# A change to a kernel

A Trainium2 kernel in raw Bass. Each change is traced through the code before it is run; then its result is given, and at the end why.

## The inputs

The reference program's inputs, by name, type and shape:

~~~text
x: float32 [6250, 96]
src: int32 [200000]
dst: int32 [200000]
edge_attr_96: float32 [200000, 96]
L0_gnn_W_edge: float32 [96, 96]
L0_gnn_b_edge: float32 [96]
L0_gnn_eps: float32 []
L0_gnn_W1: float32 [96, 96]
L0_gnn_b1: float32 [96]
L0_gnn_W2: float32 [96, 96]
L0_gnn_b2: float32 [96]
L1_gnn_W: float32 [96, 96]
L1_gnn_b: float32 [96]
~~~

## The kernel

This version passes the check below. Parts that the changes do not touch are left out, as marked.

~~~python
from contextlib import ExitStack
import math
import numpy as np
import concourse.bass as bass
from concourse import mybir
F32 = mybir.dt.float32
F16 = mybir.dt.float16
I16 = mybir.dt.int16
I32 = mybir.dt.int32
ALU = mybir.AluOpType
ACT = mybir.ActivationFunctionType
AX = mybir.AxisListType
P = 128
N = 6250
E = 200000
D = 96
NP = 125
NJ = N // NP
LN_EPS = 1e-5
MSG_EPS = 1e-7
T = 8
CE = T * P
T_END = -(-E // P) % T
NS = 4
RS = 8
IS = 16
NC = -(-E // (CE * NS)) * NS
HC = NC // 2
WIN = 128
WIN_LOG2 = 7
WN = 8
WC = WN * NJ
NB = -(-N // P)
BW = P // WN
BU = 6
FEAT = 5760
NE = 4
HIGH_ON_ACT = (2, 4)
NW2 = 2
NWIN = NB * BW
NPAD = NB * P - 1
NW = NPAD + 1 + WIN
MAXWIN = NW // WIN + 1
NT = NC * T
QT = -(-NT // P)
SC = 12
NSTEP = NC * SC
assert NSTEP > NT + NWIN - 1
GS = 3
GC = SC // GS
CB = 4
PW = 2
NPAIR = NWIN // PW
PB = CB // PW
OB = 4
SB = 392
assert NPAIR == SB and NPAIR % OB == 0
MW = 20
assert MW >= SC + GC + 2
MS = 5
LO_SCALE = 2048.0
P_SCALE = 0.25
COUNT_MAX = 2048.0
JG = 5
NG = NJ // JG
UC = 250
UP = UC // NJ
HB = 4
TH = T // 2
TL = T - 1
NU = 5
UN = NJ // NU
AU = 7
EVEN = NP // 16 * 16
def gnn_kernel(nc, x, src, dst, tile_src, tile_dst, edge_t, w_edge_t, b_edge, eps,
               w1_t, b1, w2_t, b2, wg, bg, out):
    table0 = nc.dram_tensor("table0", (N, D), F32, kind="Internal").ap()
    table1 = nc.dram_tensor("table1", (N, 2 * D), F32, kind="Internal").ap()
    residual = nc.dram_tensor("residual", (N, D), F32, kind="Internal").ap()
    counts = nc.dram_tensor("counts", (P, NWIN, WC), F16, kind="Internal").ap()
    with ExitStack() as ctx:
        def sb(name, shape, dt=F32):
            return ctx.enter_context(nc.sbuf_tensor(name, shape, dt))
        def sem(name):
            return ctx.enter_context(nc.semaphore(name))
        xs = sb("xs", [NP, NJ, D])
        features_buf = sb("features_buf", [P, NJ * D])
        hs = features_buf[0:NP, :].rearrange("p (j d) -> p j d", d=D)
        planes = sb("planes", [P, 2 * NW])
        acc = planes[0:D, :].rearrange("f (a n) -> f a n", a=2)
        zone = sb("zone", [P, NS * CE + SC * WC // 2])
        rows_buf = sb("rows_buf", [P, BW * WC])
        onehot = sb("onehot", [P, 2, T, WIN])
        onehot_x = sb("onehot_x", [P, T, WIN])
        index = sb("index", [P, IS, T], I32)
        dstf = sb("dstf", [P, NC * T])
        first_bc = sb("first_bc", [P, NC])
        rel_x = sb("rel_x", [P, T])
        win_step = sb("win_step", [P, MAXWIN])
        iota_w = sb("iota_w", [P, WIN])
        iota_c = sb("iota_c", [P, WC], I16)
        ident = sb("ident", [P, P])
        upper = sb("upper", [P, P])
        ones = sb("ones", [P, P])
        ones16 = sb("ones16", [P, P], F16)
        zeros = sb("zeros", [P, WC])
        iota_i = sb("iota_i", [P, P], I32)
        iota_d = sb("iota_d", [P, P], I32)
        iota_ti = sb("iota_ti", [P, QT], I32)
        iota_t = sb("iota_t", [P, QT])
        step_i = sb("step_i", [P, MAXWIN], I32)
        span = sb("span", [P, 2, NC])
        ends = sb("ends", [HC, 2, 2])
        dspan = sb("dspan", [HC, 2])
        ispan = sb("ispan", [HC, 2], I32)
        more_i = sb("more_i", [HC, 2], I32)
        more = sb("more", [HC, 2])
        diag = sb("diag", [HC, 2, HC])
        meta = sb("meta", [1, NC, MW], I32)
        tail = sb("tail", [1, NC + 1, 3], I32)
        ready = sb("ready", [1, NPAIR], I32)
        tstat = sb("tstat", [P, 3, QT])
        tstat_i = sb("tstat_i", [P, 3, QT], I32)
        tile_win = sb("tile_win", [P, 3, QT])
        disorder = sb("disorder", [P, QT])
        bad = sb("bad", [P, 4])
        good = sb("good", [P, 3])
        reach = sb("reach", [P, QT])
        last_win = sb("last_win", [P, QT])
        row_sum = sb("row_sum", [P, NPAIR])
        fast = sb("fast", [1, 1], I32)
        exp_bias = sb("exp_bias", [P, 1])
        wet = sb("wet", [P, D])
        w1s = sb("w1s", [D, D])
        w2s = sb("w2s", [D, D])
        bias2 = sb("bias2", [NP, D])
        wgs = sb("wgs", [D + 1, D])
        b1c = sb("b1c", [D, 1])
        epsc = sb("epsc", [D, 1])
        epsp = sb("epsp", [D, 1])
        final = sb("final", [P, BU, D])
        node_t = sb("node_t", [P, 2, P])
        moments = sb("moments", [NP, NJ, 6])
        mean_var = sb("mean_var", [NP, NJ, 2])
        deviations = sb("deviations", [NP, NJ])
        inverse = sb("inverse", [NP, NJ])
        shift = sb("shift", [NP, NJ])
        ln_eps = sb("ln_eps", [P, 2])
        soft = sb("soft", [P, 2, 4, 2 * D])
        rows = rows_buf[:, 0:RS * T * D].rearrange("p (s t d) -> p s t d", s=RS, t=T)
        rows_x = rows_buf[:, 0:NS * T * 2 * D].rearrange("p (s t d) -> p s t d", s=NS, t=T)
        edges = zone[:, 0:NS * CE].rearrange("p (s e) -> p s e", s=NS)
        pair_hot = zone[:, NS * CE:].bitcast(F16).rearrange("p (s c) -> p s c", s=SC)
        o1, o2, o3 = NW + NSTEP, NW + NSTEP * 3 // 2, NW + NSTEP * 3 // 2 + SC * P
        step_pair = planes[:, NW:o1]
        step_row = planes[:, o1:o2].bitcast(F16)
        row_hot = planes[:, o2:o3].bitcast(F16).rearrange("p (s k r) -> p s k r", s=2, k=SC)
        m0 = OB * PW * WC // 2
        msg = features_buf[:, m0:m0 + 2 * T * D].rearrange("p (s t d) -> p s t d", s=2, t=T)
        count_out = features_buf[:, 0:m0].bitcast(F16).rearrange("p (s w c) -> p s w c", s=OB, w=PW)
        t_dst = planes[:, NW:NW + QT * P]
        t_row = planes[:, NW + QT * P:NW + 2 * QT * P]
        t_src = zone[:, NS * CE:NS * CE + QT * P]
        parts = planes[:, o2:o2 + 3 * QT * P // 2].bitcast(F16).rearrange("p (k q e) -> p k q e", k=3, q=QT)
        step_tile = zone[:, NS * CE:NS * CE + NSTEP]
        flat_hot = onehot[:, :, :, :].rearrange("p a b c -> p (a b c)")
        iota_s = flat_hot[:, 0:NSTEP // 2].bitcast(I16)
        neg_win = flat_hot[:, NSTEP // 2:NSTEP // 2 + SB]
        after = flat_hot[:, NSTEP // 2 + SB:NSTEP // 2 + SB + P]
        corner = flat_hot[:, NSTEP // 2 + SB + P:NSTEP // 2 + SB + 2 * P]
        odd_s = iota_s[:, 0:NWIN].rearrange("p (k w) -> p k w", w=PW)[:, :, PW - 1]
        masks = onehot_x[:, :, :].rearrange("p a b -> p (a b)")[:, 0:MS * SB // 2].bitcast(F16).rearrange(
            "p (s c) -> p s c", s=MS)
        scratch = zone[0:NP, 0:(NE + NW2) * UN * D].rearrange("p (s j d) -> p s j d", j=UN, d=D)
        exps, products = scratch[:, 0:NE], scratch[:, NE:NE + NW2]
        units = [slice(u * UN, (u + 1) * UN) for u in range(NU)]
        HJ = NJ // 2
        stage = rows_buf[0:NP, 0:HJ * 2 * D].rearrange("p (j d) -> p j d", d=2 * D)
        uT = rows_buf[0:D, 0:N]
        h1t = zone[0:D + 1, 0:NB * P]
        own = zone[:, FEAT:FEAT + BU * D].rearrange("p (u d) -> p u d", u=BU)
        table16 = planes[:, 0:NJ * 2 * D].bitcast(F16).rearrange("p (j d) -> p j d", j=NJ)
        blocks = [buf.bitcast(F16) for buf in (planes[:, NJ * 2 * D:NJ * 2 * D + BW * WC // 2],
                                               rows_buf[:, 0:BW * WC // 2], rows_buf[:, BW * WC // 2:])]
        ps = ctx.enter_context(nc.psum_tensor("ps", [P, 8, 512], F32))
        ea_ps = ps[:, 0:2, 0:TH * D]
        sum_ps = [ps[0:D, 2 + k, 0:2 * WIN] for k in range(2)]
        count_ps = ps[:, 4:4 + CB, :].rearrange("p b c -> p (b c)")
        iota_ps = [ps[:, 2 + k, 2 * WIN:3 * WIN] for k in range(2)]
        x_in = [sem(f"x_in{u}") for u in range(NU)]
        filled = sem("filled")
        w_in = sem("w_in")
        dst_in = sem("dst_in")
        tile_dst_in = sem("tile_dst_in")
        tile_src_in = sem("tile_src_in")
        iota_ready = sem("iota_ready")
        const_ready = sem("const_ready")
        eps_ready = sem("eps_ready")
        variance = sem("variance")
        deviation = sem("deviation")
        scaled = sem("scaled")
        features = sem("features")
        more_features = sem("more_features")
        bias_row = sem("bias_row")
        bias_added = sem("bias_added")
        table_out = sem("table_out")
        span_ready = sem("span_ready")
        span_turned = sem("span_turned")
        windows_ready = sem("windows_ready")
        meta_ps = sem("meta_ps")
        meta_ready = sem("meta_ready")
        bad_ready = sem("bad_ready")
        bad_ps = sem("bad_ps")
        most_ready = sem("most_ready")
        before_ps = sem("before_ps")
        tail_out = sem("tail_out")
        part_ready = sem("part_ready")
        part_cast = sem("part_cast")
        row_out = sem("row_out")
        mask_ready = sem("mask_ready")
        mask_used = sem("mask_used")
        tile_ps = sem("tile_ps")
        part_ps = sem("part_ps")
        ready_ps = sem("ready_ps")
        part_out = sem("part_out")
        epsp_ready = sem("epsp_ready")
        turned = sem("turned")
        turned_out = sem("turned_out")
        hidden_ps = sem("hidden_ps")
        hidden_out = sem("hidden_out")
        node_ps = sem("node_ps")
        node_out = sem("node_out")
        fast_ready = sem("fast_ready")
        update_ready = sem("update_ready")
        out_done = sem("out_done")
        vchain = sem("vchain")
        gathers_begun = sem("gathers_begun")
        iota_moved = sem("iota_moved")
        index_in = [sem(f"index_in{h}") for h in range(2)]
        edges_in = [sem(f"edges_in{h}") for h in range(2)]
        rows_in = [sem(f"rows_in{u}") for u in range(RS)]
        last_in = [sem(f"last_in{u}") for u in range(RS)]
        x_index = [sem(f"x_index{h}") for h in range(2)]
        x_rows = [sem(f"x_rows{u}") for u in range(NS)]
        ea_done = sem("ea_done")
        add_done = sem("add_done")
        msg_done = sem("msg_done")
        onehot_done = sem("onehot_done")
        sum_done = sem("sum_done")
        acc_done = sem("acc_done")
        layer_summed = sem("layer_summed")
        x_first = [sem(f"x_first{l}") for l in range(2)]
        x_onehot = [sem(f"x_onehot{l}") for l in range(2)]
        x_sum = [sem(f"x_sum{l}") for l in range(2)]
        x_acc = [sem(f"x_acc{l}") for l in range(2)]
        row_done = sem("row_done")
        pair_done = sem("pair_done")
        step_done = sem("step_done")
        moved = sem("moved")
        cleared = sem("cleared")
        first_clear = sem("first_clear")
        stored = [sem(f"stored{u}") for u in range(OB)]
        logit_ready = sem("logit_ready")
        exp_ready = sem("exp_ready")
        stage_ready = sem("stage_ready")
        stage_out = sem("stage_out")
        fexp_ready = sem("fexp_ready")
        exp_high = [sem(f"exp_high{k}") for k in range(2)]
        exp_low = sem("exp_low")
        weighted_ready = sem("weighted_ready")
        weighted_high = sem("weighted_high")
        parts_ready = sem("parts_ready")
        general_step = sem("general_step")
        block_in = [sem(f"block_in{u}") for u in range(3)]
        block_ps = sem("block_ps")
        soft_done = sem("soft_done")
        soft_turned = sem("soft_turned")
        soft_step = [sem(f"soft_step{k}") for k in range(6)]
        soft_added = sem("soft_added")
        ones_ready = sem("ones_ready")
        residual_out = sem("residual_out")
        own_out = sem("own_out")
        residual_in = [sem(f"residual_in{u}") for u in range(BU)]
        final_ps = sem("final_ps")
        final_ready = sem("final_ready")
        final_out = [sem(f"final_out{u}") for u in range(BU)]
        def load(engine, row, lo, n, most):
            regs = [engine.alloc_register(engine_name(engine) + f"_reg{k}") for k in range(n)]
            engine.reg_load(regs, row[0:1, bass.ds(lo, n)])
            values = [engine.snap(r, min_val=0, max_val=m) for r, m in zip(regs, most)]
            for r in regs:
                engine.free_register(r)
            return values
        def at_least_zero(engine, value, most):
            reg = engine.alloc_register(engine_name(engine) + "_low")
            engine.reg_alu(reg, value, 0, ALU.max)
            bounded = engine.snap(reg, min_val=0, max_val=most)
            engine.free_register(reg)
            return bounded
        names = [0]
        def engine_name(engine):
            names[0] += 1
            return f"meta{names[0]}"
        flat_meta = meta[:, :, :].rearrange("a c m -> a (c m)")
        flat_tail = tail[:, :, :].rearrange("a c m -> a (c m)")
        def by_column(buf):
            return buf.rearrange("f (p j) -> f j p", j=NJ)
        def turned_group(dest, g):
            return [(by_column(dest)[:, g * JG + j0:g * JG + j0 + n, :],
                     ps[0:D, 2 * (g % 2) + b, 0:n * P].rearrange("f (j p) -> f j p", p=P)[:, :, 0:NP])
                    for b, j0, n in ((0, 0, 4), (1, 4, 1))]
        def fast_of(engine):
            engine.wait_ge(fast_ready, 1)
            return engine.value_load(fast[0:1, 0:1], min_val=0, max_val=1)
        def tile_groups(b):
            return range(max(0, b * SB - NWIN) // P, min(QT, (b * SB + SB - 1) // P + 1))
        def by_tile(buf, dt):
            return buf.bitcast(dt).rearrange("p (q e) -> p q e", q=QT)
        own_rows = table0
        def wait_high(engine, u):
            on_act = u in HIGH_ON_ACT
            engine.wait_ge(exp_high[on_act], sum((v in HIGH_ON_ACT) == on_act for v in range(u + 1)))
        t1 = table1.rearrange("(p j) d -> p j d", j=NJ)
        block = ctx.enter_context(nc.Block())
        @block.sync
        def _(sp):
            def load_index(c, half):
                u = half * (IS // 2)
                sp.dma_start(index[:, u:u + IS // 2, :].rearrange("p s t -> p (s t)"),
                             src[:, bass.ds(c * T, T * IS // 2)]).then_inc(index_in[half], 16)
            def load_edges(c, half):
                u = half * (NS // 2)
                sp.dma_start(edges[0:D, u:u + NS // 2, :].rearrange("f s e -> f (s e)"),
                             edge_t[:, bass.ds(c * CE, CE * NS // 2)]).then_inc(edges_in[half], 16)
            nodes = x.rearrange("(p j) d -> p j d", j=NJ)
            for u in range(NU):
                for part in (slice(0, EVEN), slice(EVEN, NP)):
                    sp.dma_start(xs[part, units[u], :], nodes[part, units[u], :]).then_inc(x_in[u], 16)
            sp.wait_ge(x_in[NU - 2], 32)
            sp.dma_start(dstf[:, :].bitcast(I32), dst).then_inc(dst_in, 16)
            for half in range(2):
                load_index(half * (IS // 2), half)
            sp.dma_start(t_dst.bitcast(I32), tile_dst).then_inc(tile_dst_in, 16)
            sp.dma_start(t_src.bitcast(I32), tile_src).then_inc(tile_src_in, 16)
            for buf, w in ((wet[0:D, :], w_edge_t), (w1s[:, :], w1_t), (w2s[:, :], w2_t), (bias2[:, :], b2.to_broadcast([NP, D])),
                           (wgs[0:D, :], wg), (wgs[D:D + 1, :], bg), (b1c[:, :], b1)):
                sp.dma_start(buf, w).then_inc(w_in, 16)
            sp.dma_start(epsc[:, :], eps.to_broadcast([D, 1])).then_inc(w_in, 16)
            sp.wait_ge(bias_row, 1)
            sp.dma_start(wet[D:D + 1, :], b_edge).then_inc(w_in, 16)
            for half in range(2):
                load_edges(half * NS // 2, half)
            def edges_after(c, half):
                sp.wait_ge(ea_done, c + 2)
                load_edges(c + NS, half)
            def index_after(c, half):
                sp.wait_ge(add_done, c + 2 * RS)
                load_index(c + IS, half)
            with sp.Fori(0, NC // IS - 1) as i:
                for u in range(0, IS, 2):
                    edges_after(i * IS + u, u // 2 % 2)
                    if u % RS == RS - 2:
                        index_after(i * IS + (u + 2 - RS), u // RS)
            for c in range(NC - IS - NS, NC - NS, 2):
                edges_after(c, c // 2 % 2)
                if c == NC - NS - IS + RS - 2:
                    index_after(c + 2 - RS, 0)
            with sp.If(fast_of(sp) > 0):
                def block_load(b):
                    sp.dma_start(blocks[b % 3], counts[:, b * BW:(b + 1) * BW, :].rearrange("p w c -> p (w c)")
                                 ).then_inc(block_in[b % 3], 16)
                def own_store(u):
                    sp.wait_ge(features, NU + u + 1)
                    for part in (slice(0, EVEN), slice(EVEN, NP)):
                        sp.dma_start(own_rows.rearrange("(p j) d -> p j d", j=NJ)[part, units[u], :],
                                     hs[part, units[u], :]).then_inc(own_out, 16)
                block_load(0)
                sp.wait_ge(node_out, NG)
                block_load(1)
                for part in (slice(0, EVEN), slice(EVEN, NP)):
                    sp.dma_start(residual.rearrange("(p j) d -> p j d", j=NJ)[part], xs[part, :, :]
                                 ).then_inc(residual_out, 16)
                for u in range(NU - 2):
                    own_store(u)
                for u in range(NU - 2, NU):
                    own_store(u)
                block_load(2)
                sp.wait_ge(own_out, 2 * NU * 16)
                sp.wait_ge(step_done, SC + NSTEP)
                for b in range(2):
                    sp.dma_start(own[:, b, :], own_rows[b * P:(b + 1) * P, :]).then_inc(residual_in[b], 16)
                for b in range(3, NB):
                    sp.wait_ge(block_ps, b)
                    block_load(b)
            with sp.Else():
                for half in range(2):
                    sp.wait_ge(stage_ready, half + 1)
                    sp.dma_start(t1[:, half * HJ:(half + 1) * HJ, :], stage).then_inc(stage_out, 16)
                sp.wait_ge(node_out, 2 * NG)
                sp.dma_start(out.rearrange("(p j) d -> p j d", j=NJ), xs[:, :, :]).then_inc(out_done, 16)
                sp.wait_ge(out_done, 16)
            sp.end_ifs()
        @block.gpsimd
        def _(pool):
            nc.gpsimd.iota(iota_d[:, :], pattern=[[1, P]], base=0, channel_multiplier=-1).then_inc(iota_ready, 1)
            nc.gpsimd.iota(iota_i[:, :], pattern=[[1, P]], base=0, channel_multiplier=0).then_inc(iota_ready, 1)
            nc.gpsimd.iota(iota_ti[:, :], pattern=[[P, QT]], base=0, channel_multiplier=1).then_inc(iota_ready, 1)
            nc.gpsimd.iota(step_i[:, :], pattern=[[WIN, MAXWIN]], base=WIN,
                           channel_multiplier=0).then_inc(iota_ready, 1)
            nc.gpsimd.memset(ones[:, :], 1.0).then_inc(filled, 1)
            nc.gpsimd.memset(ones16[:, :], 1.0).then_inc(filled, 1)
            nc.gpsimd.iota(iota_s, pattern=[[1, NSTEP]], base=0, channel_multiplier=0,
                           allow_small_or_imprecise_dtypes=True).then_inc(iota_ready, 1)
            nc.gpsimd.iota(iota_c[:, :], pattern=[[1, WC]], base=0, channel_multiplier=0,
                           allow_small_or_imprecise_dtypes=True).then_inc(iota_ready, 1)
            nc.gpsimd.memset(zeros[:, :], 0.0).then_inc(filled, 1)
            pool.wait_ge(filled, 3)
            pool.wait_ge(iota_ready, 6)
            nc.gpsimd.memset(node_t[D:P, :, :], 1.0).then_inc(filled, 1)
            pool.wait_ge(scaled, NU)
            nc.gpsimd.memset(zone[D:P, 0:NS * CE], 1.0).then_inc(filled, 1)
            def gather(into, table, at, signal, last, tiles=T):
                for t in range(tiles):
                    nc.gpsimd.indirect_dma_start(
                        out=into[:, t, :], out_offset=None, in_=table,
                        in_offset=bass.IndirectOffsetOnAxis(ap=at[:, t:t + 1], axis=0)).then_inc(signal if t < TL else last, 16)
            def chunk_rows(i, u, paced=True, tiles=T):
                c = i * IS + u
                if u:
                    pool.wait_ge(rows_in[(u - 1) % RS], i * (2 * 16 * TL) + ((u - 1) // RS + 1) * (16 * TL))
                if paced:
                    pool.wait_ge(ea_done, c - (RS - 2))
                if u % RS == 0:
                    pool.wait_ge(index_in[u % IS // RS], (i + (u // IS + 1)) * 16)
                pool.sem_inc(gathers_begun, 1)
                gather(rows[:, u % RS], table0, index[:, u % IS], rows_in[u % RS], last_in[u % RS], tiles)
            pool.wait_ge(table_out, 2 * NU * 16)
            for u in range(RS):
                chunk_rows(0, u, False)
            with pool.Fori(0, (NC - RS) // IS) as i:
                for u in range(RS, RS + IS):
                    chunk_rows(i, u)
            for u in range(RS + (NC - RS) // IS * IS, NC - 1):
                chunk_rows(0, u)
            chunk_rows(0, NC - 1, tiles=T_END)
            with pool.If(fast_of(pool) < 1):
                pool.wait_ge(step_done, SC + NSTEP)
                nc.gpsimd.memset(zone[D:P, NS * CE:NB * P], 1.0).then_inc(ones_ready, 1)
                pool.wait_ge(stage_out, 32)
                with pool.Fori(0, NC // NS) as i:
                    for u in range(NS):
                        pool.wait_ge(sum_done, i * NS + (u + NC + 2))
                        pool.wait_ge(x_index[u // 2], (i + 1) * 16)
                        pool.sem_inc(gathers_begun, 1)
                        gather(rows_x[:, u], table1, index[:, u], x_rows[u], x_rows[u])
            pool.end_ifs()
        @block.tensor
        def _(pe):
            pe.sem_inc(sum_done, NS)
            pe.sem_inc(step_done, SC)
            pe.sem_inc(mask_used, MS)
            pe.sem_inc(block_ps, 2)
            def transposes(layer):
                for g in range(NG):
                    pe.wait_ge(features, layer * NU + g * JG // UN + 1)
                    if layer == 0 and (g + 1) * JG % UN == 0:
                        pe.wait_ge(more_features, g * JG // UN + 1)
                    if g >= 2:
                        pe.wait_ge(turned_out, layer * NG + g - 1)
                    for k in range(JG):
                        last = nc.tensor.transpose(
                            ps[0:D, 2 * (g % 2) + k // 4, (k % 4) * P:(k % 4) * P + NP],
                            hs[:, g * JG + k, :], ident[0:NP, 0:NP])
                    last.then_inc(turned, 1)
            def sums(layer, u, into, hot, tiles=range(T)):
                values = (msg[:, u % 2], rows_x[:, u])[layer]
                for part in range(layer + 1):
                    for t in tiles:
                        last = nc.tensor.matmul(into[:, part * WIN:(part + 1) * WIN],
                                                values[:, t, part * D:(part + 1) * D],
                                                hot[:, t, :], start=(t == 0), stop=(t == T - 1))
                return last
            def more_sums(layer, u, more_of, before_of):
                with pe.If(more_of > 0):
                    with pe.Fori(0, more_of) as k:
                        pe.wait_ge(x_onehot[layer], before_of + k + 1)
                        sums(layer, u, sum_ps[u % 2], onehot_x[:, :, :]).then_inc(x_sum[layer], 1)
            def edge_linear(u, half):
                for t in range(half * TH, (half + 1) * TH):
                    last = nc.tensor.matmul(ea_ps[:, half, (t % TH) * D:(t % TH + 1) * D],
                                            edges[:, u, t * P:(t + 1) * P], wet[:, :], start=True, stop=True)
                return last
            def count_checks(g):
                if g == 0:
                    pe.wait_ge(bad_ready, 2)
                    nc.tensor.transpose(ps[0:1, 6, 0:P], bad[:, 2:3], ident[:, :]).then_inc(bad_ps, 1)
            def node_layer(ready, n_ready, inputs, weight, layer):
                pe.wait_ge(ready, n_ready)
                for g in range(NG):
                    if g >= 4:
                        pe.wait_ge(node_out, layer * NG + g - 3)
                    for k in range(JG):
                        last = nc.tensor.matmul(ps[0:NP, g % 4, k * D:(k + 1) * D],
                                                inputs[:, g * JG + k, :], weight[:, :],
                                                start=True, stop=True)
                    last.then_inc(node_ps, 1)
                    if layer == 0:
                        count_checks(g)
            pe.wait_ge(const_ready, 1)
            pe.wait_ge(filled, 4)
            pe.wait_ge(span_ready, 1)
            for q in range(2):
                for half in range(2):
                    last = nc.tensor.transpose(ps[0:HC, 6, (2 * q + half) * P:(2 * q + half + 1) * P],
                                               span[:, q, half * HC:(half + 1) * HC], ident[:, :])
            last.then_inc(span_turned, 1)
            transposes(0)
            pe.wait_ge(windows_ready, 1)
            for half in range(2):
                nc.tensor.matmul(ps[0:1, 7, half * HC:(half + 1) * HC], ends[:, 0, half:half + 1],
                                 ident[0:HC, 0:HC], start=True, stop=True)
                nc.tensor.matmul(ps[0:1, 7, NC + half * HC:NC + (half + 1) * HC], more[:, half:half + 1],
                                 ident[0:HC, 0:HC], start=True, stop=True)
            nc.tensor.matmul(ps[0:1, 5, 0:HC], more[:, 0:1], upper[0:HC, 0:HC], start=True, stop=True)
            nc.tensor.matmul(ps[0:1, 5, HC:NC], more[:, 0:1], ones[0:HC, 0:HC], start=True, stop=False)
            nc.tensor.matmul(ps[0:1, 5, HC:NC], more[:, 1:2], upper[0:HC, 0:HC], start=False, stop=True)
            nc.tensor.matmul(ps[:, 4, 0:NC], ones[0:HC, :], diag[:, :, :].rearrange("p a b -> p (a b)"),
                             start=True, stop=True).then_inc(meta_ps, 1)
            pe.wait_ge(most_ready, 1)
            nc.tensor.matmul(ps[:, 6, P:P + QT], after, tstat[:, 1, :], start=True, stop=True)
            nc.tensor.matmul(ps[:, 6, 2 * P:2 * P + QT], corner, tstat[:, 1, :], start=True, stop=True
                             ).then_inc(before_ps, 1)
            pe.wait_ge(bad_ready, 1)
            nc.tensor.matmul(ps[:, 6, 0:1], ones[:, :], bad[:, 0:1], start=True, stop=True).then_inc(bad_ps, 1)
            pe.wait_ge(turned_out, NG)
            pe.wait_ge(tail_out, 5)
            done = 0
            for b in range(NSTEP // SB):
                groups = tile_groups(b)
                for q in groups:
                    done += 1
                    pe.wait_ge(mask_ready, done)
                    last = nc.tensor.matmul(ps[:, b, 0:SB], ones16[:, :], masks[:, (done - 1) % MS, :],
                                            start=(q == groups[0]), stop=(q == groups[-1]))
                    last.then_inc(mask_used, 1)
                pe.wait_ge(mask_used, MS + done)
                pe.sem_inc(tile_ps, 1)
            for q in range(QT):
                done += 1
                pe.wait_ge(mask_ready, done)
                last = nc.tensor.matmul(ps[:, 6, 0:NPAIR], ones16[:, :], masks[:, (done - 1) % MS, :],
                                        start=(q == 0), stop=(q == QT - 1))
                last.then_inc(mask_used, 1)
            pe.wait_ge(mask_used, MS + done)
            pe.sem_inc(ready_ps, 1)
            for b in range(NSTEP // SB):
                groups = tile_groups(b)
                pe.wait_ge(part_out, b + 1)
                pe.wait_ge(part_cast, 3)
                if b >= 2:
                    pe.wait_ge(row_out, b - 1)
                for q in groups:
                    done += 1
                    pe.wait_ge(mask_ready, done)
                    for k in range(3):
                        last = nc.tensor.matmul(ps[:, 3 * (b % 2) + k, 0:SB], parts[:, k, q, :],
                                                masks[:, (done - 1) % MS, :],
                                                start=(q == groups[0]), stop=(q == groups[-1]))
                    last.then_inc(mask_used, 1)
                pe.wait_ge(mask_used, MS + done)
                pe.sem_inc(part_ps, 1)
            pe.wait_ge(w_in, 16 * 9)
            pe.wait_ge(part_out, 2 + NSTEP // SB)
            pe.wait_ge(row_out, NSTEP // SB)
            for k in range(CB):
                last = nc.tensor.matmul(ps[:, 4 + k, 0:WC], ones16[:, :], zeros[:, 0:WC // 2].bitcast(F16),
                                        start=True, stop=False, skip_group_check=True)
            last.then_inc(first_clear, 1)
            pe.wait_ge(edges_in[0], 16)
            pe.wait_ge(filled, 5)
            edge_linear(0, 0)
            edge_linear(0, 1).then_inc(ea_done, 1)
            pe.wait_ge(meta_ready, 1)
            def count_steps(c, u, g, banks, free):
                pe.wait_ge(pair_done, c * GC + (g + 1))
                pe.wait_ge(cleared, free)
                for k in range(GS):
                    nc.tensor.matmul(count_ps[:, bass.ds(banks[k], WC)], row_hot[:, u % 2, g * GS + k, :],
                                     pair_hot[:, g * GS + k, :], start=False, stop=False,
                                     skip_group_check=True).then_inc(step_done, 1)
            def steps_of(c):
                values = load(pe, flat_meta, c * MW, SC + GC + 2,
                              [(CB - 1) * 512] * SC + [NPAIR] * GC + [MAXWIN, NC * MAXWIN])
                free = [at_least_zero(pe, values[SC + g], NPAIR) for g in range(GC)]
                more_of, before_of = values[SC + GC:]
                return ([(values[g * GS:(g + 1) * GS], free[g]) for g in range(GC)],
                        [more_of, at_least_zero(pe, before_of, NC * MAXWIN)])
            def chunk(i, u, ends=False):
                c = i * NS + u
                v = (u + 1) % NS
                steps, more_at = steps_of(c)
                pe.wait_ge(row_done, c + 1)
                count_steps(c, u, 0, *steps[0])
                pe.wait_ge(msg_done, c + 1)
                pe.wait_ge(edges_in[v // 2], (i + (1 if v else 2)) * 16)
                edge_linear(v, 0)
                count_steps(c, u, 1, *steps[1])
                edge_linear(v, 1).then_inc(ea_done, 1)
                pe.wait_ge(onehot_done, c + 1)
                pe.wait_ge(acc_done, c + 1)
                sums(0, u, sum_ps[u % 2], onehot[:, u % 2], range(0, TH))
                count_steps(c, u, 2, *steps[2])
                sums(0, u, sum_ps[u % 2], onehot[:, u % 2], range(TH, T)).then_inc(sum_done, 1)
                if ends:
                    more_sums(0, u, *more_at)
                    last_sums(c + 1, u + 1)
                count_steps(c, u, 3, *steps[3])
                if not ends:
                    more_sums(0, u, *more_at)
            def last_sums(c, u):
                pe.wait_ge(msg_done, c + 1)
                pe.wait_ge(onehot_done, c + 1)
                pe.wait_ge(acc_done, c + 1)
                for t in range(T_END):
                    last = nc.tensor.matmul(sum_ps[u % 2][:, 0:WIN], msg[:, u % 2, t, :], onehot[:, u % 2, t, :],
                                            start=(t == 0), stop=(t == T_END - 1))
                last.then_inc(sum_done, 1)
                more_of, before_of = load(pe, flat_tail, (c + 1) * 3, 2, [MAXWIN, NC * MAXWIN])
                more_sums(0, u, more_of, at_least_zero(pe, before_of, NC * MAXWIN))
            with pe.Fori(0, NC // NS - 1) as i:
                for u in range(NS):
                    chunk(i, u)
            for u in range(NS - 1):
                chunk(NC // NS - 1, u, u == NS - 2)
            last_steps, _ = steps_of(NC - 1)
            pe.wait_ge(row_done, NC)
            pe.wait_ge(layer_summed, 1)
# ... lines 638 to 647 left out
                def block_sums(s, b):
                    pe.wait_ge(block_in[b % 3], (b // 3 + 1) * 16)
                    pe.wait_ge(soft_done, s + 1)
                    for j in range(NJ):
                        last = nc.tensor.matmul(
                            ps[:, s % 2, 0:4 * D], blocks[b % 3][0:NP].rearrange("p (d j) -> p j d", j=NJ)[:, j, :],
                            table16[0:NP, j, :], start=(j == 0), stop=(j == NJ - 1))
                    last.then_inc(block_ps, 1)
                def turn(b, u):
                    pe.wait_ge(soft_done, b + 3)
                    pe.wait_ge(soft_added, b + 1)
                    nc.tensor.transpose(ps[0:D, 2 + u % 2, 0:P], soft[:, u % 2, 3, 0:D], ident[:, :]
                                        ).then_inc(soft_turned, 1)
                def finish(b, u):
                    pe.wait_ge(soft_added, b + 3)
                    pe.wait_ge(final_ready, b + 1)
                    nc.tensor.matmul(ps[:, 4 + u % 2, 0:D], node_t[0:D + 1, u % 2, :], wgs[:, :],
                                     start=True, stop=True).then_inc(final_ps, 1)
# ... lines 666 to 704 left out
        def _(act):
# ... lines 706 to 708 left out
            def deviation_of(layer, u):
                act.wait_ge(variance, layer * NU + u + 1)
                nc.scalar.activation(deviations[:, units[u]], mean_var[:, units[u], 1], ACT.Sqrt,
                                     bias=ln_eps[0:NP, 0:1]).then_inc(deviation, 1)
            def feature(layer, u):
                act.wait_ge(scaled, layer * NU + u + 1)
                for j in range(u * UN, u * UN + (AU, UN)[layer]):
                    last = nc.scalar.activation(hs[:, j, :], xs[:, j, :], ACT.Relu, scale=inverse[:, j:j + 1],
                                                bias=shift[:, j:j + 1])
                last.then_inc(features, 1)
            def norm(layer, store):
                deviation_of(layer, 0)
                for u in range(1, NU):
                    deviation_of(layer, u)
                    feature(layer, u - 1)
                    store(u - 1)
                feature(layer, NU - 1)
                store(NU - 1)
            def table_store(u):
                act.wait_ge(features, u + 1)
                act.wait_ge(more_features, u + 1)
                for part in (slice(0, EVEN), slice(EVEN, NP)):
                    act.dma_start(table0.rearrange("(p j) d -> p j d", j=NJ)[part, units[u], :],
                                  hs[part, units[u], :]).then_inc(table_out, 16)
            def load_index(c, half):
                u = half * (NS // 2)
                act.dma_start(index[:, u:u + NS // 2, :].rearrange("p s t -> p (s t)"),
                              src[:, bass.ds(c * T, T * NS // 2)]).then_inc(x_index[half], 16)
# ... lines 737 to 761 left out
            def close(p, k, needed):
                bank = count_ps.rearrange("p (b c) -> p b c", b=CB)[:, PW * (k % PB):PW * (k % PB + 1), 0:WC]
                act.wait_ge(step_done, at_least_zero(act, needed, SC + NSTEP))
                act.wait_ge(stored[k], p * (16 // OB) + (16 - k * (16 // OB)))
                nc.scalar.activation(count_out[:, k], bank, ACT.Copy,
                                     accum_out=row_sum[:, bass.ds(p, 1)]).then_inc(moved, 1)
                act.wait_ge(moved, p + 1)
                nc.scalar.activation(bank, zeros[:, :].rearrange("p (w c) -> p w c", w=1).to_broadcast([P, PW, WC]),
                                     ACT.Copy).then_inc(cleared, 1)
                act.dma_start(counts[:, bass.ds(p * PW, PW), :], count_out[:, k]).then_inc(stored[k], 16)
            act.wait_ge(table_out, 2 * NU * 16)
            act.wait_ge(filled, 5)
            act.wait_ge(first_clear, 1)
            act.wait_ge(meta_ready, 1)
# ... lines 776 to 789 left out
                def exp_of(u):
                    act.wait_ge(features, NU + u + 1)
                    if u >= NE:
                        act.wait_ge(weighted_ready, u - NE + 1)
                        wait_high(act, u - NE)
                        act.wait_ge(exp_low, u - NE + 1)
                    nc.scalar.activation(exps[:, u % NE], hs[:, units[u], :], ACT.Exp, bias=exp_bias[0:NP, 0:1]
                                         ).then_inc(fexp_ready, 1)
                def exp_high_of(u):
                    act.wait_ge(fexp_ready, u + 1)
                    nc.scalar.activation(table16[0:NP, units[u], 2 * D:3 * D], exps[:, u % NE], ACT.Copy,
                                         scale=1.0 / LO_SCALE).then_inc(exp_high[1], 1)
                def product_high(u):
                    act.wait_ge(weighted_ready, u + 1)
                    nc.scalar.activation(table16[0:NP, units[u], 0:D], products[:, u % NW2], ACT.Copy,
                                         scale=1.0 / LO_SCALE).then_inc(weighted_high, 1)
# ... lines 806 to 820 left out
                def rows_of(s):
                    n = min(P, N - s * P)
                    return n, slice(s * P, s * P + n)
                def residual_load(s):
                    n, rows_at = rows_of(s)
                    if s >= 2:
                        act.dma_start(own[0:n, s % BU, :], own_rows[rows_at, :]).then_inc(residual_in[s % BU], 16)
                    act.dma_start(final[0:n, s % BU, :], residual[rows_at, :]).then_inc(residual_in[s % BU], 16)
# ... lines 829 to 859 left out
            def chained(signal):
                steps = [0]
                def chain(ins):
                    steps[0] += 1
                    ins.then_inc(signal, 1)
                    dve.wait_ge(signal, steps[0])
                return chain
            chain = chained(vchain)
            def moments_of(layer, u):
                for j in range(u * UN, (u + 1) * UN):
                    last = nc.vector.bn_stats(out=moments[:, j, :], in_=xs[:, j, :])
                chain(last)
                for j in range(u * UN, (u + 1) * UN):
                    last = nc.vector.bn_aggr(out=mean_var[:, j, :], in_=moments[:, j, :])
                last.then_inc(variance, 1)
            def scale_of(layer, u):
                dve.wait_ge(deviation, layer * NU + u + 1)
                chain(nc.vector.reciprocal(inverse[:, units[u]], deviations[:, units[u]]))
                nc.vector.scalar_tensor_tensor(shift[:, units[u]], mean_var[:, units[u], 0], -1.0,
                                               inverse[:, units[u]], ALU.mult, ALU.mult).then_inc(scaled, 1)
            def features_of(u):
                dve.wait_ge(scaled, u + 1)
                for j in range(u * UN + AU, (u + 1) * UN):
                    last = nc.vector.tensor_scalar(hs[:, j, :], xs[:, j, :], inverse[:, j:j + 1], shift[:, j:j + 1],
                                                   ALU.mult, ALU.add)
                chain(last)
                rest = hs[:, u * UN + AU:(u + 1) * UN, :]
                nc.vector.tensor_scalar(rest, rest, 0.0, None, ALU.max).then_inc(more_features, 1)
            def hot(into, n, columns, numbers=iota_w[:, :]):
                return nc.vector.tensor_tensor(
                    into, numbers.rearrange("p (a j) -> p a j", a=1).to_broadcast([P, n, P]),
                    columns.rearrange("p (k a) -> p k a", a=1).to_broadcast([P, n, P]), ALU.is_equal)
            def add_window(layer, sums_of, first):
                window = acc[:, 0:layer + 1, bass.ds(first, WIN)]
                return nc.vector.tensor_tensor(
                    window, window, sums_of[:, 0:(layer + 1) * WIN].rearrange("f (a w) -> f a w", w=WIN), ALU.add)
# ... lines 896 to 915 left out
            def add_node(layer, g):
                dve.wait_ge(node_ps, layer * NG + g + 1)
                part = xs[:, g * JG:(g + 1) * JG, :].rearrange("p j d -> p (j d)")
                nc.vector.tensor_tensor(part, part, ps[0:NP, g % 4, 0:JG * D], ALU.add).then_inc(node_out, 1)
# ... lines 920 to 1021 left out
            def tile_masks(b, done):
                for q in tile_groups(b):
                    done += 1
                    dve.wait_ge(mask_used, done)
                    nc.vector.tensor_scalar(masks[:, (done - 1) % MS, :], step_tile[:, b * SB:(b + 1) * SB],
                                            iota_t[:, q:q + 1], None, ALU.is_equal).then_inc(mask_ready, 1)
                return done
# ... lines 1029 to 1056 left out
            def add_rows(i, u):
                dve.wait_ge(ea_done, i * IS + (u + 1))
                into = rows[:, u % RS].rearrange("p (a b) d -> p a b d", b=TH)
                rounds = i * (IS // RS) + (1 + u // RS)
                dve.wait_ge(rows_in[u % RS], rounds * (16 * TL))
                dve.wait_ge(last_in[u % RS], rounds * 16)
                nc.vector.tensor_tensor(by_bank, by_bank, into, ALU.add).then_inc(add_done, 1)
            def last_rows(c):
                ea = by_bank[:, 0, 0:T_END, :]
                dve.wait_ge(ea_done, c + 1)
                dve.wait_ge(rows_in[c % RS], (c // RS) * (16 * TL) + 16 * T_END)
                nc.vector.tensor_tensor(ea, ea, rows[:, c % RS, 0:T_END, :], ALU.add).then_inc(add_done, 1)
                dve.wait_ge(add_done, c + RS + 1)
                nc.vector.tensor_scalar(msg[:, c % 2, 0:T_END, :], ea, 0.0, None, ALU.max).then_inc(msg_done, 1)
            def take_max(i, u):
                dve.wait_ge(add_done, i * IS + (u + RS + 1))
                dve.wait_ge(sum_done, i * IS + (u + 3))
                nc.vector.tensor_scalar(msg[:, u % 2].rearrange("p (a b) d -> p a b d", b=TH), by_bank,
                                        0.0, None, ALU.max).then_inc(msg_done, 1)
            def edge_hots(i, u):
                dve.wait_ge(sum_done, i * IS + (u + 3))
                hot(onehot[:, u % 2], T, dstf[:, bass.ds(i * (IS * T) + u * T, T)], iota_ps[u % 2]
                    ).then_inc(onehot_done, 1)
            def row_hots(i, u):
                hot(row_hot[:, u % 2], SC, step_row[:, bass.ds(i * (IS * SC) + u * SC, SC)], iota_ps[u % 2]
                    ).then_inc(row_done, 1)
            def pair_hots(i, u, g):
                dve.wait_ge(step_done, i * (IS * SC) + (u * SC + (g + 1) * GS))
                for k in range(g * GS, (g + 1) * GS):
                    last = nc.vector.tensor_scalar(pair_hot[:, k, :], iota_c[:, :],
                                                   step_pair[:, bass.ds(i * (IS * SC) + (u * SC + k), 1)], None,
                                                   ALU.is_equal)
                last.then_inc(pair_done, 1)
            limits = [MAXWIN, NC * MAXWIN, NPAD]
            def period(i, u, last_values):
                pair_hots(i, u, 0)
                edge_hots(i, u + 1)
                pair_hots(i, u, 1)
                dve.wait_ge(step_done, i * (IS * SC) + (u + 1) * SC)
                row_hots(i, u + 1)
                pair_hots(i, u, 2)
                if last_values:
                    take_sums(0, u - 1, i * IS + (u - 1), last_values)
                pair_hots(i, u, 3)
            def next_rows(i, u):
                add_rows(i, u + 1)
                take_max(i, u + 1)
# ... lines 1104 to 1165 left out
                def weigh(u):
                    dve.wait_ge(fexp_ready, u + 1)
                    if u >= NW2:
                        dve.wait_ge(weighted_high, u - NW2 + 1)
                        dve.wait_ge(parts_ready, u - NW2 + 1)
                    nc.vector.scalar_tensor_tensor(products[:, u % NW2], hs[:, units[u], :], P_SCALE, exps[:, u % NE],
                                                   ALU.mult, ALU.mult).then_inc(weighted_ready, 1)
                def exp_high_of(u):
                    dve.wait_ge(fexp_ready, u + 1)
                    nc.vector.tensor_scalar(table16[0:NP, units[u], 2 * D:3 * D], exps[:, u % NE], 1.0 / LO_SCALE, None,
                                            ALU.mult).then_inc(exp_high[0], 1)
                def exp_rest(u):
                    wait_high(dve, u)
                    nc.vector.scalar_tensor_tensor(table16[0:NP, units[u], 3 * D:4 * D],
                                                   table16[0:NP, units[u], 2 * D:3 * D], -LO_SCALE, exps[:, u % NE],
                                                   ALU.mult, ALU.add).then_inc(exp_low, 1)
                def product_rest(u):
                    dve.wait_ge(weighted_ready, u + 1)
                    dve.wait_ge(weighted_high, u + 1)
                    nc.vector.scalar_tensor_tensor(table16[0:NP, units[u], D:2 * D], table16[0:NP, units[u], 0:D],
                                                   -LO_SCALE, products[:, u % NW2],
                                                   ALU.mult, ALU.add).then_inc(parts_ready, 1)
# ... lines 1188 to 1233 left out
                def add_aggregate(b, slot):
                    dve.wait_ge(soft_turned, b + 1)
                    nc.vector.tensor_copy(node_t[0:D, slot, :], ps[0:D, 2 + slot, 0:P]).then_inc(soft_added, 1)
                def add_final(b, u, i, n=P):
                    dve.wait_ge(final_ps, b + 1)
                    to = final[0:n, u % BU, :]
                    nc.vector.tensor_tensor(to, to, ps[0:n, 4 + u % 2, 0:D], ALU.add).then_inc(final_ready, 1)
# ... lines 1241 to 1286 left out
_ORDER = ("x", "src", "dst", "tile_src", "tile_dst", "edge_t", "w_edge_t", "b_edge", "eps",
          "w1_t", "b1", "w2_t", "b2", "wg", "bg")
def kernel(x, src, dst, edge_attr_96, L0_gnn_W_edge, L0_gnn_b_edge, L0_gnn_eps, L0_gnn_W1, L0_gnn_b1,
# ... lines 1290 to 1292 left out
    def tiles(a, n, pad):
        full = np.full((n * P,), pad, np.int32)
        full[:E] = np.asarray(a)
        return full.reshape(n, P)
    def by_tile(t):
        return np.ascontiguousarray(t.reshape(QT, P, P).transpose(1, 0, 2).reshape(P, QT * P))
# ... lines 1299 to 1320 left out
    args = [nc.dram_tensor(k, arrays[k].shape, mybir.dt.from_np(arrays[k].dtype), kind="ExternalInput").ap()
            for k in _ORDER]
    out = nc.dram_tensor("out", (N, D), F32, kind="ExternalOutput").ap()
# ... lines 1324 to 1327 left out
~~~

## The check

Each version is built for the chip and then run in the instruction-level simulator with its race detector on. The run must end, and the outputs must be finite and agree with the reference within bounds. A version can fail by a data race, a semaphore race, a deadlock, NaN or inf, wrong values, a read of memory that it has not written, or a refusal by the build. The simulator fills memory that was never written with NaN and refuses most reads of bytes that still belong to an earlier tile.

## Change 1, to the kernel above

~~~diff
--- before.py
+++ after.py
@@ -105,6 +105,7 @@
         ones16 = sb("ones16", [P, P], F16)
         zeros = sb("zeros", [P, WC])
         iota_i = sb("iota_i", [P, P], I32)
+        idle = sb("idle", [P, 512])
         iota_d = sb("iota_d", [P, P], I32)
         iota_ti = sb("iota_ti", [P, QT], I32)
         iota_t = sb("iota_t", [P, QT])
@@ -236,6 +237,7 @@
         vchain = sem("vchain")
         gathers_begun = sem("gathers_begun")
         iota_moved = sem("iota_moved")
+        idled = sem("idled")
         index_in = [sem(f"index_in{h}") for h in range(2)]
         edges_in = [sem(f"edges_in{h}") for h in range(2)]
         rows_in = [sem(f"rows_in{u}") for u in range(RS)]
@@ -430,10 +432,16 @@
                     pool.wait_ge(rows_in[(u - 1) % RS], i * (2 * 16 * TL) + ((u - 1) // RS + 1) * (16 * TL))
                 if paced:
                     pool.wait_ge(ea_done, c - (RS - 2))
+                    pool.wait_ge(idled, c - 1)
+                elif u > 1:
+                    pool.wait_ge(idled, u - 1)
                 if u % RS == 0:
                     pool.wait_ge(index_in[u % IS // RS], (i + (u // IS + 1)) * 16)
                 pool.sem_inc(gathers_begun, 1)
+                if u:
+                    nc.gpsimd.memset(idle[:, :], 0.0).then_inc(idled, 1)
                 gather(rows[:, u % RS], table0, index[:, u % IS], rows_in[u % RS], last_in[u % RS], tiles)
+            pool.wait_ge(filled, 5)
             pool.wait_ge(table_out, 2 * NU * 16)
             for u in range(RS):
                 chunk_rows(0, u, False)
~~~

### Trace

1. The diff, hunk by hunk.
 - Hunk 1 adds the SBUF tensor `idle`, [128, 512] F32, 2048 bytes per partition, between `iota_i` and `iota_d`.
 - Hunk 2 adds the semaphore `idled`.
 - Hunk 3, in `chunk_rows`, adds a wait `idled >= c - 1` when paced, or `idled >= u - 1` for unpaced `u > 1`. It adds a Pool memset of `idle` with an increment of `idled` when `u` is nonzero, placed between `sem_inc(gathers_begun, 1)` and the gathers. Before `table_out` it adds `pool.wait_ge(filled, 5)`.

2. Space. Constants: NJ=50, NC=196, QT=13, WC=400, NW=6400, MAXWIN=51, NPAIR=392, NSTEP=2352.
 - Large buffers: xs 19200, features_buf 19200, planes 51200, zone 25984, rows_buf 25600, onehot 8192, onehot_x 4096: 153472.
 - index 512, dstf 6272, first_bc 784, rel_x 32, win_step 204, iota_w 512, iota_c 800: 162588.
 - ident, upper, ones 1536, ones16 256, zeros 1600, iota_i and iota_d 1024, iota_ti and iota_t 104, step_i 204: 167312.
 - span 1568, five small HC tensors 48, diag 784, meta 15680, tail 2364, ready 1568: 189324.
 - Statistics, flags and row_sum, through exp_bias: 191552.
 - Five weight or bias rows 1920, three columns 12, final 2304, node_t 1024, norm tensors 2008, soft 6144: 204964.
 
 Rechecking the norm tensors (1200+400+200+200+200+8 = 2208) corrects this to 205164. With `idle` it is 207212. The Trainium skill's SBUF page puts about 208 KiB, 212992 bytes, in reach after the descriptor scratch. That leaves about 5,600 bytes, and rounding some 70 tensors up to 32 bytes costs at most about 2.2 KB. It fits.

3. Semaphore count. The single names and the lists printed add up to 146, and `idled` makes 147 of the 256 on the core. Some may be reserved.

4. Can the memset be refused? It writes F32 zeros to SBUF from GpSimd, the same form as `memset(zeros[:, :], 0.0)`. No PSUM operand appears. A shift of 2048 bytes in later addresses keeps their alignment.

5. Does `pool.wait_ge(filled, 5)` end? Increments on Pool are ones, ones16, zeros (3), node_t (4), zone (5). All five are issued before the wait, the fifth after `scaled >= NU`. `scaled` comes from `scale_of` on the vector queue and needs deviations and x, never a gather. The printed PE and ACT programs already wait for 5. Completion of the zone memset does not need anything later on Pool, so the wait ends.

6. First trips of `idled`.
 - u=0: no wait, no memset.
 - u=1: no wait, memset, giving 1.
 - u=2: waits for 1, memset, giving 2.
 - u=7: waits for 6, then gives 7.
 
 Each wait precedes its own memset, so no instruction waits on itself.

7. Loop trips. `Fori(0, 188 // 16)` has i = 0..10 and u = 8..23, c = 16i + u.
 - i=0, u=8: wait 7; memsets from chunks 1..7 give 7.
 - i=0, u=23: wait 22, giving 23.
 - i=1, u=8: c=24, wait 23.
 - i=5, u=12: c=92, wait 91, and chunks 1..91 have given 91.
 - i=10, u=23: c=183, wait 182, giving 183.
 
 Does `if u` skip one inside the loop? u is at least 8, so never.

8. After the loop, u = 184..194 with i=0. u=184 waits 183; u=194 waits 193. The final call, c=195, waits 194 and gives 195. The wait value always equals the total issued earlier.

9. Do two memsets of `idle` overlap unordered? The GPSIMD page of the Trainium skill says successive Pool instructions are no barrier between Q7 cores. Chunk c's memset follows a wait for the completion increments of every earlier memset, so the write-after-write is ordered by a semaphore. For u=1 there is no predecessor. Nothing printed reads `idle`.

10. Can different increments meet one `idled` wait? Value c-1 needs all c-1 increments, and at that point no further one is issued. The threshold has one meaning.

11. Neighbours. `gathers_begun` still rises once per chunk before its gathers; no printed line waits on it. The memset delays the gathers but touches none of `rows`, `index` or their semaphores. The old waits on `rows_in`, `ea_done` and `index_in` all remain. No cycle arises: memset completion needs only Pool and its shared port, which a VectorE instruction holds for one instruction at most.

12. The last memset (`idled` = 195) is never waited for. Does that leave a hazard? `idle` is its own allocation, and the later general-path memset writes `zone`, so no access conflicts.

13. Weighing. No certain or possible fault was found. The riskiest new access is the repeated write of `idle`, closed by `pool.wait_ge(idled, c - 1)` and its unpaced twin. The residual risk is space and any unseen wait on `gathers_begun`. The forecast is that the version delays gathers and still passes.

Verdict before the run: it passes the check (chance of passing: 93 in 100).

### Result

The version passed the check. It also gave the right result on a Trainium2 chip.

## Why change 1 passed

A near version failed with a data race:

~~~text
RaceCondition: Serialization hazard (Pool instruction with Q7 core 0 writing SBUF partitions 96-111 then Pool instruction with Q7 core 6 writing SBUF partitions 96-111): the earlier instruction is Pool instruction #16 and engine Pool is only synchronized with Pool instructions through #14 when the current instruction issues; two Q7 cores both reading, or both writing, the same 16 SBUF partitions at the same time can corrupt data and hang the Pool engine (seen on trn2 hardware). Make the Pool engine wait for the earlier instruction's completion before it issues the current one.
Earlier instruction:
[cut]
~~~

From that version to this one:

~~~diff
--- before.py
+++ after.py
@@ -442,4 +442,5 @@
                     nc.gpsimd.memset(idle[:, :], 0.0).then_inc(idled, 1)
                 gather(rows[:, u % RS], table0, index[:, u % IS], rows_in[u % RS], last_in[u % RS], tiles)
+            pool.wait_ge(filled, 5)
             pool.wait_ge(table_out, 2 * NU * 16)
             for u in range(RS):
~~~

The rule comes from the near version's message: two Q7 cores must not write the same 16 SBUF partitions at once, whichever tensor they write. The settled core mapping counts cores from the operand's start partition. `memset(zone[D:P, 0:NS * CE], 1.0)` starts at partition 96, so core 0 writes 96-111. The first added `memset(idle[:, :], 0.0)`, at u=1, starts at 0, so core 6 writes 96-111.

The `idled` waits do not order that pair: u=1 has none, and `idled` counts only idle memsets. `table_out` does not wait for the zone fill either. Without the extra line the run reported core 0 then core 6 on 96-111. The earlier instruction, #16, is likely the zone memset, since the message is cut before naming it.

The line that differs, `pool.wait_ge(filled, 5)`, makes Pool wait for all five fills, including those of `node_t` and `zone` that start at 96. Later idle memsets share one mapping.

Before the change, the printed Pool compute writes after the zone fill started at D too (`zone[D:P, NS * CE:NB * P]`), which keeps the same cores. Before the `node_t` fill, `pool.wait_ge(filled, 3)` and `pool.wait_ge(iota_ready, 6)` covered the change from start 0 to 96.

The trace in hindsight. The forecast was right, but the deciding hazard was missed. Step 5 only asked whether the `filled` wait ends.

Step 9, "For u=1 there is no predecessor", holds only among the memsets of `idle`, which is all that step compared. The `node_t` and `zone` fills precede it on Pool and write 96-127 with other cores, so the step looked at too few instructions.

Step 12, "`idle` is its own allocation ... so no access conflicts", is false reasoning: the rule goes by partitions. The general-path fill starts at 96, and no printed wait covers `idled` = 195. Whether that branch ran is not shown.

Step 13 is false in naming the repeated write of `idle` as the riskiest new access; the near version had `pool.wait_ge(idled, c - 1)` and its twin and failed.

The byte sums and 146 semaphores recount correctly. The result settles the doubts about space and, for this run, `gathers_begun`, on which no printed line waits.

To carry over. When adding a GpSimd compute instruction, compare its start partition with those of earlier Pool instructions not yet waited for: different starts can put two Q7 cores on the same partitions even in separate tensors.
